# A change to a kernel

A Trainium2 kernel in raw Bass. Each change is traced through the code before it is run; then its result is given, and at the end why.

## The inputs

From the reference program:

~~~python
kernel_name = 'mk_macaron_d1_jaxref_r8_54efab'
_drawn_inputs = setup_inputs
def setup_inputs(seed: int=0):
    np.random.seed(seed)
    _w = jnp.asarray
    def _L0_attn_setup():
        import jax, jax.numpy as jnp
        import numpy as np
        B, S, D, H = (2, 256, 128, 16)
        HD = D // H
        def _rope_cos_sin(seq_len, head_dim, base=10000.0):
            i = jnp.arange(head_dim // 2, dtype=jnp.float32)
            theta = base ** (-2.0 * i / head_dim)
            m = jnp.arange(seq_len, dtype=jnp.float32)
            ang = jnp.outer(m, theta)
            return (jnp.cos(ang), jnp.sin(ang))
        def _apply_rope(x, cos, sin):
            xr = x[..., 0::2]
            xi = x[..., 1::2]
            c = cos[None, :, None, :]
            s = sin[None, :, None, :]
            out_r = xr * c - xi * s
            out_i = xr * s + xi * c
            return jnp.stack([out_r, out_i], axis=-1).reshape(x.shape)
        key = jax.random.key(seed)
        ks = jax.random.split(key, 7)
        sc = 1.0 / np.sqrt(D)
        return {'x': jax.random.normal(ks[0], (B, S, D), dtype=jnp.float32), 'wq_w': jax.random.normal(ks[1], (D, D), dtype=jnp.float32) * sc, 'wq_b': jax.random.normal(ks[2], (D,), dtype=jnp.float32) * 0.01, 'wk_w': jax.random.normal(ks[3], (D, D), dtype=jnp.float32) * sc, 'wk_b': jax.random.normal(ks[4], (D,), dtype=jnp.float32) * 0.01, 'wv_w': jax.random.normal(ks[5], (D, D), dtype=jnp.float32) * sc, 'wv_b': jax.random.normal(ks[6], (D,), dtype=jnp.float32) * 0.01}
    _L0_attn_in = _L0_attn_setup()
    def _L0_ffn_setup():
        import jax, jax.numpy as jnp
        import numpy as np
        key = jax.random.key(seed)
        k1, k2, k3, k4 = jax.random.split(key, 4)
        B, T, M = (4, 256, 128)
        E, F = (16, 512)
        x = jax.random.normal(k1, (B, T, M), dtype=jnp.float32) * 0.02
        Wg = jax.random.normal(k2, (M, E), dtype=jnp.float32) * 0.02
        w1 = jax.random.normal(k3, (E, M, F), dtype=jnp.float32) * 0.02
        w2 = jax.random.normal(k4, (E, F, M), dtype=jnp.float32) * 0.02
        return {'x': x, 'Wg': Wg, 'w1': w1, 'w2': w2}
    _L0_ffn_in = _L0_ffn_setup()
    _d = {'L0_attn_x': _L0_attn_in['x'], 'L0_attn_wq_w': _L0_attn_in['wq_w'], 'L0_attn_wq_b': _L0_attn_in['wq_b'], 'L0_attn_wk_w': _L0_attn_in['wk_w'], 'L0_attn_wk_b': _L0_attn_in['wk_b'], 'L0_attn_wv_w': _L0_attn_in['wv_w'], 'L0_attn_wv_b': _L0_attn_in['wv_b'], 'L0_ffn_Wg': _L0_ffn_in['Wg'], 'L0_ffn_w1': _L0_ffn_in['w1'], 'L0_ffn_w2': _L0_ffn_in['w2']}
    _x0 = _d['L0_attn_x']
    _d['L0_attn_x'] = jax.random.normal(jax.random.fold_in(jax.random.key(seed), 1), (8, 512, 128), dtype=_x0.dtype)
    del _x0
    return _d
def setup_inputs(seed=0):
    import zlib
    import numpy as np
    out = dict(_drawn_inputs(seed))
    spreads = {}
    factors = {'L0_attn_wq_b': 8.0,
     'L0_attn_wk_b': 8.0,
     'L0_attn_wv_b': 5.327,
     'L0_ffn_Wg': 8.0,
     'L0_ffn_w1': 8.0,
     'L0_ffn_w2': 8.0}
    for name, (base, spread) in spreads.items():
        noise = np.random.default_rng([zlib.crc32(name.encode()), seed]).standard_normal(out[name].shape)
        drawn = base * np.exp(spread * noise) if base else spread * noise
        out[name] = jnp.asarray(drawn.astype(out[name].dtype))
    for name, factor in factors.items():
        out[name] = (out[name] * factor).astype(out[name].dtype)
    return out
~~~

## The kernel

This version passes the check below. Parts that the changes do not touch are left out, as marked.

~~~python
from contextlib import ExitStack
import concourse.bass as bass
from concourse import mybir
ALU = mybir.AluOpType
ACT = mybir.ActivationFunctionType
AX = mybir.AxisListType
F32 = mybir.dt.float32
BF16 = mybir.dt.bfloat16
I32 = mybir.dt.int32
U32 = mybir.dt.uint32
P = 128
BATCH, SEQ, D = 8, 512, 128
TOKENS = BATCH * SEQ
TT = SEQ // P
EXPERTS, HID = 16, 512
CAP = TOKENS // EXPERTS
ST = CAP // P
FC = HID // P
ROW = D + 2 + EXPERTS
LOGITS = D + 2
EPS = 1e-5
NOWHERE = 1 << 20
UNROLL = 4
class Steps:
    def __init__(self, eng, sem, start=0):
        self.eng, self.sem, self.start, self.n = eng, sem, start, 0
    def did(self, instruction):
        instruction.then_inc(self.sem, 1)
# ... lines 29 to 35 stand in the diff
GROUPS = TILES // GROUP
TABLE = 2
NO_ROW = TOKENS
HEADS, HEAD_DIM = 16, 8
QUADS = HEADS // 4
# ... lines 41 to 49 left out
UNITS = 8
ALL_QUADS = BATCH * QUADS
# ... lines 52 to 57 stand in the diff
    with ExitStack() as ctx:
        def sb(name, shape, dt):
            return ctx.enter_context(nc.sbuf_tensor(name, shape, dt))
        def sem(name):
            return ctx.enter_context(nc.semaphore(name))
        y_rows = nc.dram_tensor("y_rows", (TOKENS + 1, D), F32).ap()
        slots = nc.dram_tensor("slots", (TOKENS, ROW), F32).ap()
# ... lines 65 to 67 left out
        iota_low = sb("iota_low", [P, EXPERTS], F32)
        numbers = sb("numbers", [P, TOKENS // P], I32)
# ... lines 70 to 75 left out
        stage = sb("stage", [P, STAGES, TT, ROW], F32)
        xn_t = sb("xn_t", [P, 2, SEQ], F32)
        minus_half = sb("minus_half", [P, TT], F32)
# ... lines 79 to 84 stand in the diff
        loc = sb("loc", [P, TT], F32)
        base = sb("base", [P, TT], F32)
        over = sb("over", [P, TT], F32)
        dest = sb("dest", [P, STAGES, TT], I32)
# ... lines 89 to 126 left out
        psum = ctx.enter_context(nc.psum_tensor("psum", [P, 8, 512], F32))
# ... lines 128 to 171 left out
        dispatched = [sem(f"dispatched{s}") for s in range(STAGES)]
        xn_t_placed = sem("xn_t_placed")
        xn_t_ready = sem("xn_t_ready")
        logits_ready = sem("logits_ready")
        below_ready = sem("below_ready")
# ... lines 177 to 183 stand in the diff
        slot_xn_ready = sem("slot_xn_ready")
        slot_xn_t_placed = sem("slot_xn_t_placed")
# ... lines 186 to 197 left out
        rope_sb = sb("rope_sb", [P, 2, SEQ], F32)
        x1_rows = sb("x1_rows", [P, 4, TT, D], F32)
        prep_y = sb("prep_y", [P, 2, TT, D], F32)
        prep_stats = sb("prep_stats", [P, TT, 6], F32)
        prep_moments = sb("prep_moments", [P, TT, 2], F32)
        prep_spread = sb("prep_spread", [P, TT], F32)
        prep_rstd = sb("prep_rstd", [P, TT], F32)
        prep_xn = sb("prep_xn", [P, TT, D], F32)
        prep_xn_t = sb("prep_xn_t", [P, SEQ], F32)
        proj = sb("proj", [P, 4, SEQ], F32)
        turned = sb("turned", [P, 2, SEQ], F32)
# ... lines 209 to 229 left out
        y_gathered = [sem(f"y_gathered{s}") for s in range(2)]
# ... lines 231 to 235 left out
        half_xn_ready = sem("half_xn_ready")
        half_placed = sem("half_placed")
        x1_ready = sem("x1_ready")
        y_weighed = sem("y_weighed")
        prep_stats_ready = sem("prep_stats_ready")
        prep_moments_ready = sem("prep_moments_ready")
        prep_rstd_ready = sem("prep_rstd_ready")
        prep_xn_ready = sem("prep_xn_ready")
        v_filled = sem("v_filled")
        ring_cleared = sem("ring_cleared")
        rope_step = sem("rope_step")
        roped = sem("roped")
# ... lines 248 to 252 left out
        quad_loaded = [sem(f"quad_loaded{g}") for g in range(QUADS)]
# ... lines 254 to 262 left out
        prep_placed = sem("prep_placed")
        prep_kept = sem("prep_kept")
# ... lines 265 to 273 left out
        def keep_array_busy(pe, count, bank):
            for _ in range(count):
                nc.tensor.matmul(psum[:, bank, 0:2 * P], counters[:, 0, :], counters[:, :, :].rearrange("p a b -> p (a b)"),
                                 start=True, stop=True)
# ... lines 278 to 441 left out
        def read_table(dve):
            table = psum[:, 6, 0:ST * TABLE * EXPERTS].rearrange("p (s i e) -> p s i e", s=ST, i=TABLE)
            dve.wait_ge(table_placed, GROUPS)
            nc.vector.tensor_copy(token_tile[:, :, :], table[:, :, 1, :]).then_inc(table_step, 1)
# ... lines 446 to 491 stand in the diff
                i = nc.tensor.transpose(psum[:, bank, t * P:(t + 1) * P], stage[:, s, t, 0:D], ident[:, :])
            i.then_inc(xn_t_placed, 1)
        def gate_logits(pe, r, s, bank):
# ... lines 495 to 499 left out
        def count_places(pe, r, bank):
            pe.wait_ge(onehot_ready, r + 1)
# ... lines 502 to 508 left out
            for t in range(TT):
                i = nc.tensor.matmul(psum[:, bank, 128:128 + EXPERTS], counters[:, 1, :], onehot[:, t, :],
                                     start=False, stop=t == TT - 1, skip_group_check=True)
            i.then_inc(place_ready, 1)
# ... lines 513 to 526 stand in the diff
                sp.wait_ge(w1_used, n - UNROLL + 1)
            sp.dma_start(w1_ring[:, k, :], w1[n % EXPERTS]).then_inc(w1_loaded[k], 16)
        def gather_slots(pool, n):
# ... lines 530 to 532 left out
            for s in range(ST):
                pool.indirect_dma_start(
                    out=slot_rows[:, k, s, 0:D], out_offset=None, in_=x[:, :],
                    in_offset=bass.IndirectOffsetOnAxis(ap=token_of[:, s, n:n + 1].bitcast(U32), axis=0),
                    bounds_check=TOKENS - 1, oob_is_err=False).then_inc(slots_gathered[k], 16)
# ... lines 538 to 542 left out
        def wait_slots(dve, n):
            k, turn = n % UNROLL, n % EXPERTS // UNROLL
# ... lines 545 to 548 left out
        def wait_rows(dve, n):
            k, turn = n % UNROLL, n % EXPERTS // UNROLL
# ... lines 551 to 752 left out
        RING_ORDER = ring_order()
        RING_AT = {item: at for at, item in enumerate(RING_ORDER)}
        def ring_bank(item):
            return 2 + 2 * (RING_AT[item] % 3)
        def wait_ring(pe, item):
            if RING_AT[item] >= 3:
                kind, q, j = RING_ORDER[RING_AT[item] - 3]
                pe.wait_ge(scores_used if kind == "scores" else max_used, q * UNITS + j + 1)
        def batch_bench(b):
# ... lines 762 to 776 stand in the diff
            for b in range(BATCH):
                uses = batch_bench(b)
                for g in range(QUADS):
                    q = b * QUADS + g
# ... lines 781 to 789 left out
        def bench_done(what):
            kind, n = what[:2]
# ... lines 792 to 795 left out
            if kind == "sums":
                return (sums_ready, n + 1) if n < ALL_PAIRS - 1 else (attended_ready, ALL_QUADS)
            if kind == "tokens":
                return xn_t_ready, n + 1
# ... lines 800 to 806 stand in the diff
        BENCH |= {("turn", 0): 2, ("v", 0): 7} | {("project", 0, c): 3 + c for c in range(4)}
        def wait_bench(pe, what):
            at = BENCH_ORDER.index((what, BENCH[what])) if (what, BENCH[what]) in BENCH_ORDER else 0
            for earlier, bank in reversed(BENCH_ORDER[:at]):
                if bank == BENCH[what]:
                    pe.wait_ge(*bench_done(earlier))
                    return
        def load_x1(sp, n):
            if n >= 4:
                sp.wait_ge(x2_ready, n - 3)
            sp.dma_start(x1_rows[:, n % 4, :, :], x[n * SEQ:(n + 1) * SEQ, :].rearrange("(t p) d -> p t d", p=P)
                         ).then_inc(x1_loaded[n % 4], 16)
        def gather_y_tile(pool, n, t, gathered):
            pool.indirect_dma_start(
# ... lines 821 to 831 stand in the diff
            for k in range(UNROLL):
                pool.wait_ge(y_written[k], 16 * (EXPERTS // UNROLL))
            for t in range(TT):
                gather_y_tile(pool, 0, t, half_gathered[t // 2])
        def wait_y(eng, n):
            eng.wait_ge(x1_loaded[n % 4], 16 * (n // 4 + 1))
            eng.wait_ge(y_gathered[n % 2], 16 * TT * (n // 2 + n % 2))
            eng.wait_ge(weights_ready, GROUPS)
            if n > 0:
                eng.wait_ge(x1_ready, n)
# ... lines 842 to 884 left out
        def keep_half_turned(act, h):
# ... lines 886 to 888 left out
            else:
                act.wait_ge(prep_placed, 1)
            return nc.scalar.copy(prep_xn_t[:, columns], psum[:, HALF_BANKS[h], columns])
        def rotate_placed(dve, c, side):
            at = 2 * c + side
            dve.wait_ge(prep_placed, 2 + at)
            nc.vector.scalar_tensor_tensor(proj[:, at, :], psum[:, BENCH["project", 0, at], :], bias_sb[:, at:at + 1],
                                           rope_sb[:, side, :], ALU.add, ALU.mult).then_inc(sides_rotated, 1)
        def add_rotated(dve, c):
# ... lines 898 to 938 stand in the diff
            pe.wait_ge(prep_xn_ready, n)
            wait_bench(pe, ("turn", n))
            for t in range(TT):
                i = nc.tensor.transpose(psum[:, BENCH["turn", n], t * P:(t + 1) * P], prep_xn[:, t, :], ident[:, :])
            i.then_inc(prep_placed, 1)
        def prep_keep_turned(act, n):
            act.wait_ge(prep_placed, n * PREPARED + 1)
            nc.scalar.copy(prep_xn_t[:, :], psum[:, BENCH["turn", n], :]).then_inc(prep_kept, 1)
        def project(pe, n, c):
            pe.wait_ge(prep_kept, kept_before(n) + 1)
            wait_bench(pe, ("project", n, c))
            w = (wq_sb, wk_sb)[c // 2][:, c % 2, :]
            nc.tensor.matmul(psum[:, BENCH["project", n, c], :], w, prep_xn_t[:, :], start=True, stop=True
                             ).then_inc(prep_placed, 1)
        def keep_projection(act, n, c):
            act.wait_ge(prep_placed, n * PREPARED + 2 + c)
            if n > 0:
                act.wait_ge(roped, (n - 1) * 2 + 1 + c // 2)
            nc.scalar.activation(proj[:, c, :], psum[:, BENCH["project", n, c], :], ACT.Identity,
                                 bias=bias_sb[:, c:c + 1]).then_inc(prep_kept, 1)
        def project_v(pe, n):
            pe.wait_ge(prep_kept, kept_before(n) + 1)
# ... lines 961 to 964 left out
            i.then_inc(prep_placed, 1)
        def keep_v(act, n):
            act.wait_ge(prep_placed, (n + 1) * PREPARED)
            if n >= 3:
# ... lines 969 to 982 stand in the diff
                eng.wait_ge(parts_written[c], n * 16 * PARTS)
            copy(parts[:, c, 0, :], turned[:, c, :]).then_inc(first_part_ready, 1)
        def take_rest(eng, unit, n, c):
            eng.wait_ge(first_part_ready, n * 2 + (c + 1))
            unit.tensor_tensor(turned[:, c, :], turned[:, c, :], parts[:, c, 0, :], ALU.subtract
                                    ).then_inc(rest_ready, 1)
        def keep_second_part(eng, copy, n, c):
            eng.wait_ge(rest_ready, n * 2 + (c + 1))
            copy(parts[:, c, 1, :], turned[:, c, :]).then_inc(second_part_ready, 1)
        def keep_third_part(eng, unit, n, c):
            eng.wait_ge(second_part_ready, n * 2 + (c + 1))
            unit.tensor_tensor(parts[:, c, 2, :], turned[:, c, :], parts[:, c, 1, :], ALU.subtract
                                    ).then_inc(parts_ready, 1)
        def split(eng, unit, n, c):
            keep_first_part(eng, unit.tensor_copy, n, c)
            take_rest(eng, unit, n, c)
            keep_second_part(eng, unit.tensor_copy, n, c)
            keep_third_part(eng, unit, n, c)
# ... lines 1001 to 1024 left out
        def fill_v(pool, q):
            n, g = divmod(q, QUADS)
            pool.wait_ge(prep_kept, kept_before(n + 1))
            if q >= QUADS:
                pool.wait_ge(o_placed, q - QUADS + 1)
            nc.gpsimd.tensor_tensor(
                v_ring[:, g, :, :, g % 2 * (HEAD_DIM + 1):g % 2 * (HEAD_DIM + 1) + HEAD_DIM],
                v_flat[:, n % 3, :, 32 * g:32 * g + 32].rearrange("p t (h d) -> p t h d", h=4),
                v_bias_sb[:, 32 * g:32 * g + 32].rearrange("p (h d) -> p h d", h=4).unsqueeze(1)
                .broadcast_to([P, TT, 4, HEAD_DIM]), ALU.add).then_inc(v_filled, 1)
# ... lines 1035 to 1053 left out
        def split_shift(pool, q):
            largest, parts_of = neg_max[:, q % 2, :, :], shift_parts[:, q % 2, :, :, :]
            pool.wait_ge(max_used, (q + 1) * UNITS)
            if q >= 2:
                pool.wait_ge(shift_placed, q - 1)
            nc.gpsimd.tensor_copy(parts_of[:, :, 0, :], largest).then_inc(shift_step, 1)
            pool.wait_ge(shift_step, q * 3 + 1)
            nc.gpsimd.tensor_tensor(shift_rest[:, :, :], largest, parts_of[:, :, 0, :], ALU.subtract
                                    ).then_inc(shift_step, 1)
            pool.wait_ge(shift_step, q * 3 + 2)
            nc.gpsimd.tensor_copy(parts_of[:, :, 1, :], shift_rest[:, :, :]).then_inc(shift_step, 1)
            pool.wait_ge(shift_step, q * 3 + 3)
            nc.gpsimd.tensor_tensor(parts_of[:, :, 2, :], shift_rest[:, :, :], parts_of[:, :, 1, :], ALU.subtract
                                    ).then_inc(shift_ready, 1)
# ... lines 1068 to 1070 left out
            nc.tensor.matmul(psum[0:2 * SHIFTS * UNITS, BENCH["shift", q], 0:P],
                             shift_parts[:, q % 2, :, :, :].rearrange("p a i j -> p (a i j)"), ident_bf[:, :],
                             start=True, stop=True).then_inc(shift_placed, 1)
# ... lines 1074 to 1127 left out
                i = nc.tensor.transpose(psum[:, BENCH["sums", pair], t * P:(t + 1) * P], out_t[:, t * P:(t + 1) * P],
                                        ident[:, :])
# ... lines 1130 to 1140 left out
        def invert_sums(dve, pair):
            dve.wait_ge(sums_ready, pair + 1)
            nc.vector.reciprocal(weight[:, pair % 2, :, :], sums_kept[:, pair % 2, :, HEAD_DIM::HEAD_DIM + 1]
                                 ).then_inc(weight_ready, 1)
        def divide(pool, pair):
            pool.wait_ge(weight_ready, pair + 1)
            if pair % 2 == 0 and pair > 0:
                pool.wait_ge(x2_ready, pair // 2)
            for odd in range(2):
                first = odd * (HEAD_DIM + 1)
                nc.gpsimd.tensor_tensor(
                    attended_of(2 * pair + odd),
                    sums_kept[:, pair % 2, :, first:first + HEAD_DIM].rearrange("p (t h) d -> p t h d", t=TT),
                    weight[:, pair % 2, :, odd].rearrange("p (t h) -> p t h", t=TT).unsqueeze(3)
                    .broadcast_to([P, TT, 4, HEAD_DIM]), ALU.mult).then_inc(attended_ready, 1)
# ... lines 1156 to 1168 left out
        def add_residual(eng, unit, b):
            s = b % 2
            eng.wait_ge(attended_ready, (b + 1) * QUADS)
            if b >= 2:
                eng.wait_ge(dispatched[s], 16 * TT * (b // 2))
            if b > 0:
                eng.wait_ge(x2_passed, b * 16)
            unit.tensor_tensor(stage[:, s, :, 0:D], x1_rows[:, b % 4, :, :], attended[:, :, :], ALU.add
                               ).then_inc(x2_ready, 1)
# ... lines 1178 to 1181 left out
        def pe_batch(pe, b):
            uses = batch_bench(b)
            for g in range(QUADS):
                q = b * QUADS + g
                for j in range(UNITS):
# ... lines 1187 to 1189 left out
                    if (g, j) in uses:
# ... lines 1191 to 1201 left out
                        else:
                            wait_bench(pe, uses[g, j])
                            bank = BENCH[uses[g, j]]
# ... lines 1205 to 1214 left out
        def act_batch(act, b):
            uses = batch_bench(b)
            for g in range(QUADS):
                q = b * QUADS + g
                for j in range(UNITS):
# ... lines 1220 to 1222 left out
                    if (g, j) in uses:
                        kind, n = uses[g, j][:2]
# ... lines 1225 to 1230 left out
                        elif kind == "project":
                            keep_projection(act, n, uses[g, j][2])
                        elif kind == "v":
                            keep_v(act, n)
# ... lines 1235 to 1284 stand in the diff
                if q + 3 < ALL_QUADS:
                    load_quad(sp, q + 3)
                if q + 1 < ALL_QUADS:
# ... lines 1288 to 1291 left out
                if g == 1:
                    if b > 0:
# ... lines 1294 to 1301 stand in the diff
        LAST_QUAD = ALL_QUADS - 1
        LAST_ROUTED = BATCH - 1
# ... lines 1304 to 1323 left out
        def _(sp):
# ... lines 1325 to 1335 left out
                    load_x1(sp, n // 2 - 2)
# ... lines 1337 to 1342 stand in the diff
            write_parts(sp, 1, 0)
# ... lines 1344 to 1346 left out
            for s in range(STAGES):
                sp.wait_ge(dispatched[s], 16 * TT * (BATCH // STAGES))
# ... lines 1349 to 1356 left out
        def _(pool):
# ... lines 1358 to 1387 left out
            take_rest(pool, nc.gpsimd, 1, 0)
            split_shift(pool, 0)
            keep_second_part(pool, nc.gpsimd.tensor_copy, 1, 0)
# ... lines 1391 to 1396 stand in the diff
            pool.wait_ge(x2_passed, 16 * BATCH)
            pool_experts(pool)
        @block.vector
        def _(dve):
            nc.vector.memset(averaging[:, :], 1.0 / P).then_inc(averaging_ready, 1)
            nc.vector.memset(carry[:, :], 0.0).then_inc(carried_clear, 1)
# ... lines 1403 to 1416 left out
            for g in range(0, GROUPS, 2):
                choose_group(dve, steps, g)
                choose_group(dve, steps, g + 1)
# ... lines 1420 to 1426 stand in the diff
            steps.did(add_half(dve, 0))
            steps.settle()
            measure_half(dve, steps, 0)
            add_half(dve, 1).then_inc(x1_ready, 1)
            dve.wait_ge(x1_ready, 1)
            measure_half(dve, steps, 1)
            normalize_half(dve, 0).then_inc(half_xn_ready, 1)
            normalize_half(dve, 1).then_inc(half_xn_ready, 1)
# ... lines 1435 to 1439 left out
            take_rest(dve, nc.vector, 0, 0)
            rotate_placed(dve, 1, 1)
            keep_third_part(dve, nc.vector, 0, 0)
# ... lines 1443 to 1449 stand in the diff
                    take_max(dve, q, j)
            attend_all(dve, dve_batch)
# ... lines 1452 to 1460 stand in the diff
            for dst, src in routing_constants:
# ... lines 1462 to 1468 left out
            keep_half_turned(act, 1).then_inc(prep_kept, 1)
# ... lines 1470 to 1486 left out
        def _(pe):
# ... lines 1488 to 1503 left out
            count_group(pe, 3)
# ... lines 1505 to 1518 stand in the diff
            prep_turn(pe, 1)
            for q in range(2):
                for j in range(UNITS):
                    max_pair(pe, q, j)
                    if (q, j) in ((0, 2), (0, 3), (0, 4), (0, 5)):
                        project(pe, 1, j - 2)
                    if (q, j) == (0, 6):
# ... lines 1526 to 1531 stand in the diff
            turn_sums(pe, ALL_PAIRS - 1)
            s = (BATCH - 1) % 2
            wait_bench(pe, ("tokens", BATCH - 1))
            turn_tokens(pe, LAST_ROUTED, s, BENCH["tokens", BATCH - 1])
            gate_logits(pe, LAST_ROUTED, s, BENCH["logits", BATCH - 1])
            wait_bench(pe, ("counts", BATCH - 1))
# ... lines 1538 to 1583 left out
~~~

## The check

Each version is built for the chip and then run in the instruction-level simulator with its race detector on. The run must end, and the outputs must be finite and agree with the reference within bounds. A version can fail by a data race, a semaphore race, a deadlock, NaN or inf, wrong values, a read of memory that it has not written, or a refusal by the build. The simulator fills memory that was never written with NaN and refuses most reads of bytes that still belong to an earlier tile. The race detector takes semaphore waits and drains, with what follows from them, as order. Queue order serves between TensorE's matmuls and transposes, except in the row-tile case below; on another engine it does not order a compute instruction's write after an earlier compute instruction's read, whatever the distance. It also counts as data races, when nothing orders them, two engines on one PSUM bank and 32-partition quadrant, reads included; two matmuls from different row tiles of one tiling mode into one bank and quadrant; and two Pool instructions in which different Q7 cores both read or both write the same 16 partitions, the cores being counted from each operand's start partition. A wait on an engine's compute instruction covers its earlier compute instructions. Most reads of SBUF or PSUM bytes last written under another tensor's name are refused, padding included.

## Change 1, to the kernel above

~~~diff
--- before.py
+++ after.py
@@ -29,7 +29,6 @@
         self.n += 1
     def settle(self):
         self.eng.wait_ge(self.sem, self.start + self.n)
-ROUTE_STEPS = 10
 STAGES = 2
 TILES = TOKENS // P
 GROUP = 8
@@ -52,6 +51,11 @@
 ALL_PAIRS = ALL_QUADS // 2
 PAIR_COLS = 2 * (HEAD_DIM + 1)
 PREPARED = 6
+SHIFT_AT = 3
+USES_AT = {"turn": 5, "project0": 6, "project1": 7, "project2": 20, "project3": 28, "v": 31,
+           "sums of before": 2, "sums": 24, "tokens": 12, "logits": 17, "counts": 21}
+STEPS_AT = {"measure first": 0, "measure second": 0, "aggregate": 0, "invert before": 2, "invert": 25,
+            "top": 17, "below": 17, "first": 18, "place": 21, "loc": 23}
 def macaron_block_kernel(nc, x, wq_t, wk_t, wv_t, qk_bias, v_bias, wg, w1, w2, rope, identity, count_mats,
                          expert_iota, token_number, out):
     SCALE = 1.0 / float(HEAD_DIM) ** 0.5
@@ -79,6 +83,7 @@
         top = sb("top", [P, TT], F32)
         tied = sb("tied", [P, TT, EXPERTS], F32)
         first = sb("first", [P, TT], F32)
+        apart = sb("apart", [P, TT, EXPERTS], F32)
         onehot = sb("onehot", [P, TT, EXPERTS], BF16)
         place = sb("place", [P, TT, EXPERTS], F32)
         carry = sb("carry", [P, EXPERTS], F32)
@@ -177,7 +182,17 @@
         onehot_ready = sem("onehot_ready")
         place_ready = sem("place_ready")
         route_ready = sem("route_ready")
-        route_step = sem("route_step")
+        top_ready = sem("top_ready")
+        tied_step = sem("tied_step")
+        tied_ready = sem("tied_ready")
+        first_ready = sem("first_ready")
+        apart_ready = sem("apart_ready")
+        base_ready = sem("base_ready")
+        placed = sem("placed")
+        carry_ready = sem("carry_ready")
+        masked = sem("masked")
+        loc_ready = sem("loc_ready")
+        aim_step = sem("aim_step")
         slot_stats_ready = sem("slot_stats_ready")
         slot_moments_ready = sem("slot_moments_ready")
         slot_rstd_ready = sem("slot_rstd_ready")
@@ -446,46 +461,59 @@
             dve.wait_ge(table_step, 1)
             nc.vector.scalar_tensor_tensor(token_of[:, :, :], token_tile[:, :, :], float(P), table[:, :, 0, :],
                                            ALU.mult, ALU.add).then_inc(table_ready, 1)
-        def choose(dve, steps, r, s, bank):
-            below = stage[:, s, :, LOGITS:]
-            logits = psum[:, bank, 0:TT * EXPERTS].rearrange("p (t e) -> p t e", e=EXPERTS)
+        def logits_of(bank):
+            return psum[:, bank, 0:TT * EXPERTS].rearrange("p (t e) -> p t e", e=EXPERTS)
+        def take_top(dve, r, bank):
             dve.wait_ge(logits_ready, r + 1)
-            steps.did(nc.vector.tensor_reduce(top[:, :], logits, AX.X, ALU.max))
-            steps.settle()
-            nc.vector.tensor_tensor(below, logits, top[:, :].unsqueeze(2).broadcast_to([P, TT, EXPERTS]),
-                                    ALU.subtract).then_inc(below_ready, 1)
-            dve.wait_ge(below_ready, r + 1)
-            steps.did(nc.vector.scalar_tensor_tensor(tied[:, :, :], below, 0.0,
-                                                     iota_low[:, :].unsqueeze(1).broadcast_to([P, TT, EXPERTS]),
-                                                     ALU.is_ge, ALU.mult))
-            steps.settle()
-            steps.did(nc.vector.tensor_reduce(first[:, :], tied[:, :, :], AX.X, ALU.min))
-            steps.settle()
-            nc.vector.tensor_tensor(onehot[:, :, :], iota_low[:, :].unsqueeze(1).broadcast_to([P, TT, EXPERTS]),
-                                    first[:, :].unsqueeze(2).broadcast_to([P, TT, EXPERTS]),
-                                    ALU.is_equal).then_inc(onehot_ready, 1)
-            steps.did(nc.vector.tensor_scalar(base[:, :], first[:, :], float(EXPERTS), float(CAP),
-                                              ALU.add, ALU.mult))
-        def route(dve, steps, r, s, bank, b):
+            nc.vector.tensor_reduce(top[:, :], logits_of(bank), AX.X, ALU.max).then_inc(top_ready, 1)
+        def keep_below(dve, r, s, bank):
+            dve.wait_ge(top_ready, r + 1)
+            nc.vector.tensor_tensor(stage[:, s, :, LOGITS:], logits_of(bank),
+                                    top[:, :].unsqueeze(2).broadcast_to([P, TT, EXPERTS]), ALU.subtract
+                                    ).then_inc(below_ready, 1)
+        def mark_tied(eng, unit, r, s):
+            eng.wait_ge(below_ready, r + 1)
+            unit.tensor_scalar(tied[:, :, :], stage[:, s, :, LOGITS:], 0.0, None, ALU.is_ge).then_inc(tied_step, 1)
+            eng.wait_ge(tied_step, r + 1)
+            unit.tensor_tensor(tied[:, :, :], tied[:, :, :], iota_low[:, :].unsqueeze(1).broadcast_to([P, TT, EXPERTS]),
+                               ALU.mult).then_inc(tied_ready, 1)
+        def take_first(dve, r):
+            dve.wait_ge(tied_ready, r + 1)
+            nc.vector.tensor_reduce(first[:, :], tied[:, :, :], AX.X, ALU.min).then_inc(first_ready, 1)
+        def mark_expert(eng, unit, r):
+            eng.wait_ge(first_ready, r + 1)
+            unit.tensor_tensor(apart[:, :, :], iota_low[:, :].unsqueeze(1).broadcast_to([P, TT, EXPERTS]),
+                               first[:, :].unsqueeze(2).broadcast_to([P, TT, EXPERTS]), ALU.subtract
+                               ).then_inc(apart_ready, 1)
+            eng.wait_ge(apart_ready, r + 1)
+            unit.tensor_scalar(onehot[:, :, :], apart[:, :, :], 0.0, None, ALU.is_equal).then_inc(onehot_ready, 1)
+            unit.tensor_scalar(base[:, :], first[:, :], float(EXPERTS), float(CAP), ALU.add, ALU.mult
+                               ).then_inc(base_ready, 1)
+        def take_places(dve, r, bank):
             earlier = psum[:, bank, 64:64 + TT * EXPERTS].rearrange("p (t e) -> p t e", e=EXPERTS)
-            total = psum[:, bank, 128:128 + EXPERTS]
             dve.wait_ge(place_ready, r + 1)
-            dve.wait_ge(onehot_ready, r + 1)
-            steps.did(nc.vector.tensor_tensor(place[:, :, :], earlier,
-                                              carry[:, :].unsqueeze(1).broadcast_to([P, TT, EXPERTS]), ALU.add))
-            steps.settle()
-            steps.did(nc.vector.tensor_tensor(place[:, :, :], place[:, :, :], onehot[:, :, :], ALU.mult))
-            steps.did(nc.vector.tensor_tensor(carry[:, :], total, carry[:, :], ALU.add))
-            steps.settle()
-            steps.did(nc.vector.tensor_reduce(loc[:, :], place[:, :, :], AX.X, ALU.add))
-            steps.settle()
-            steps.did(nc.vector.tensor_tensor(base[:, :], base[:, :], loc[:, :], ALU.add))
-            steps.did(nc.vector.tensor_scalar(over[:, :], loc[:, :], float(CAP), float(NOWHERE), ALU.is_ge, ALU.mult))
-            nc.vector.tensor_scalar(stage[:, s, :, D + 1], loc[:, :], float(CAP), 0.5, ALU.is_lt, ALU.mult)
-            steps.settle()
-            nc.vector.tensor_tensor(dest[:, s, :], base[:, :], over[:, :], ALU.add)
-            nc.vector.tensor_copy(stage[:, s, :, D].bitcast(I32),
-                                  numbers[:, b * TT:(b + 1) * TT]).then_inc(route_ready, 1)
+            dve.wait_ge(carry_ready, r + 1)
+            nc.vector.tensor_tensor(place[:, :, :], earlier,
+                                    carry[:, :].unsqueeze(1).broadcast_to([P, TT, EXPERTS]), ALU.add
+                                    ).then_inc(placed, 1)
+            dve.wait_ge(placed, r + 1)
+            nc.vector.tensor_tensor(carry[:, :], psum[:, bank, 128:128 + EXPERTS], carry[:, :], ALU.add
+                                    ).then_inc(carry_ready, 1)
+        def mask_places(eng, unit, r):
+            eng.wait_ge(placed, r + 1)
+            unit.tensor_tensor(place[:, :, :], place[:, :, :], onehot[:, :, :], ALU.mult).then_inc(masked, 1)
+        def take_loc(dve, r):
+            dve.wait_ge(masked, r + 1)
+            nc.vector.tensor_reduce(loc[:, :], place[:, :, :], AX.X, ALU.add).then_inc(loc_ready, 1)
+        def aim(eng, unit, r, s, b):
+            eng.wait_ge(loc_ready, r + 1)
+            unit.tensor_scalar(over[:, :], loc[:, :], float(CAP), float(NOWHERE), ALU.is_ge, ALU.mult)
+            eng.wait_ge(base_ready, r + 1)
+            unit.tensor_tensor(base[:, :], base[:, :], loc[:, :], ALU.add).then_inc(aim_step, 1)
+            unit.tensor_scalar(stage[:, s, :, D + 1], loc[:, :], float(CAP), 0.5, ALU.is_lt, ALU.mult)
+            unit.tensor_copy(stage[:, s, :, D].bitcast(I32), numbers[:, b * TT:(b + 1) * TT])
+            eng.wait_ge(aim_step, r + 1)
+            unit.tensor_tensor(dest[:, s, :], base[:, :], over[:, :], ALU.add).then_inc(route_ready, 1)
         def turn_tokens(pe, r, s, bank):
             pe.wait_ge(x2_ready, r + 1)
             for t in range(TT):
@@ -513,14 +541,17 @@
         def keep_turned(act, r, s, bank):
             act.wait_ge(xn_t_placed, r + 1)
             nc.scalar.copy(xn_t[:, s % 2, :], psum[:, bank, :]).then_inc(xn_t_ready, 1)
+        def scatter_token_tile(pool, r, s, t):
+            if t == 0:
+                pool.wait_ge(route_ready, r + 1)
+            pool.indirect_dma_start(
+                out=slots[:, :],
+                out_offset=bass.IndirectOffsetOnAxis(ap=dest[:, s, t:t + 1].bitcast(U32), axis=0),
+                in_=stage[:, s, t, :], in_offset=None, bounds_check=TOKENS - 1,
+                oob_is_err=False).then_inc(dispatched[s], 16)
         def scatter_tokens(pool, r, s):
-            pool.wait_ge(route_ready, r + 1)
             for t in range(TT):
-                pool.indirect_dma_start(
-                    out=slots[:, :],
-                    out_offset=bass.IndirectOffsetOnAxis(ap=dest[:, s, t:t + 1].bitcast(U32), axis=0),
-                    in_=stage[:, s, t, :], in_offset=None, bounds_check=TOKENS - 1,
-                    oob_is_err=False).then_inc(dispatched[s], 16)
+                scatter_token_tile(pool, r, s, t)
         def load_w1(sp, n):
             k = n % UNROLL
             if n >= UNROLL:
@@ -762,15 +793,18 @@
             uses = {}
             for g in range(QUADS):
                 if b * QUADS + g + 1 < ALL_QUADS:
-                    uses[g, 3] = ("shift", b * QUADS + g + 1)
-                if g % 2 == 0 and b * QUADS + g > 0:
-                    uses[g, 6 if g == 2 else 5] = ("sums", (b * QUADS + g) // 2 - 1)
+                    uses[g * UNITS + SHIFT_AT] = ("shift", b * QUADS + g + 1)
+            if b > 0:
+                uses[USES_AT["sums of before"]] = ("sums", 2 * b - 1)
+            uses[USES_AT["sums"]] = ("sums", 2 * b)
             if b + 2 < BATCH:
-                uses |= {(0, 7): ("turn", b + 2), (1, 0): ("project", b + 2, 0), (2, 0): ("project", b + 2, 1),
-                         (2, 7): ("project", b + 2, 2), (3, 0): ("project", b + 2, 3), (3, 4): ("v", b + 2)}
+                for c in range(4):
+                    uses[USES_AT["project%d" % c]] = ("project", b + 2, c)
+                uses |= {USES_AT["turn"]: ("turn", b + 2), USES_AT["v"]: ("v", b + 2)}
             if b > 0:
-                uses |= {(1, 4): ("tokens", b - 1), (1, 6): ("logits", b - 1), (2, 4): ("counts", b - 1)}
-            return uses
+                for kind in ("tokens", "logits", "counts"):
+                    uses[USES_AT[kind]] = (kind, b - 1)
+            return {divmod(at, UNITS): use for at, use in uses.items()}
         def bench_order():
             order = [(("turn", 1), 0)] + [(("project", 1, c), (c + 1) % 2) for c in range(4)] + [(("v", 1), 1)]
             order.append((("shift", 0), 0))
@@ -800,7 +834,7 @@
             if kind == "logits":
                 return below_ready, n + 1
             if kind == "counts":
-                return route_step, route_start(n) + 7
+                return carry_ready, n + 2
             return prep_kept, kept_before(n) + {"turn": 1, "project": 2 + what[-1], "v": PREPARED}[kind]
         BENCH_ORDER = bench_order()
         BENCH = dict(BENCH_ORDER)
@@ -821,11 +855,13 @@
                 out=prep_y[:, n % 2, t, :], out_offset=None, in_=y_rows[:, :],
                 in_offset=bass.IndirectOffsetOnAxis(ap=y_row_of[:, n * TT + t:n * TT + t + 1].bitcast(U32), axis=0),
                 bounds_check=TOKENS, oob_is_err=False).then_inc(gathered, 16)
+        def gather_y_next(pool, n, t):
+            if t == 0 and n >= 2:
+                pool.wait_ge(x1_ready, n - 1)
+            gather_y_tile(pool, n, t, y_gathered[n % 2])
         def gather_y(pool, n):
-            if n >= 2:
-                pool.wait_ge(x1_ready, n - 1)
             for t in range(TT):
-                gather_y_tile(pool, n, t, y_gathered[n % 2])
+                gather_y_next(pool, n, t)
         def gather_first_y(pool):
             pool.wait_ge(no_row_written, 16)
             pool.wait_ge(y_row_ready, GROUPS)
@@ -898,41 +934,48 @@
             dve.wait_ge(sides_rotated, 2 + 2 * c)
             nc.vector.tensor_tensor(turned[:, c, :], proj[:, 2 * c, :], proj[:, 2 * c + 1, :], ALU.add
                                     ).then_inc(roped, 1)
-        def add_y(pool, n):
+        def weigh_y(pool, n):
             wait_y(pool, n)
             nc.gpsimd.tensor_tensor(prep_y[:, n % 2, :, :], prep_y[:, n % 2, :, :],
                                     weight_of[:, n * TT:(n + 1) * TT].unsqueeze(2).broadcast_to([P, TT, D]), ALU.mult
                                     ).then_inc(y_weighed, 1)
+        def add_y(pool, n):
             pool.wait_ge(y_weighed, n - 1)
             nc.gpsimd.tensor_tensor(x1_rows[:, n % 4, :, :], x1_rows[:, n % 4, :, :], prep_y[:, n % 2, :, :], ALU.add
                                     ).then_inc(x1_ready, 1)
-        def prep_measure(dve, n):
-            dve.wait_ge(x1_ready, n + 1)
-            if n == 1:
-                dve.wait_ge(half_xn_ready, 2)
-            else:
-                dve.wait_ge(prep_xn_ready, n - 1)
-            for t in range(TT):
+        def prep_measure_half(dve, n, h):
+            if h == 0:
+                dve.wait_ge(x1_ready, n + 1)
+                if n == 1:
+                    dve.wait_ge(half_xn_ready, 2)
+                else:
+                    dve.wait_ge(prep_xn_ready, n - 1)
+            for t in (2 * h, 2 * h + 1):
                 i = nc.vector.bn_stats(prep_stats[:, t, :], x1_rows[:, n % 4, t, :])
             i.then_inc(prep_stats_ready, 1)
-            dve.wait_ge(prep_stats_ready, n * 2 - 1)
+        def prep_aggregate(dve, n):
+            dve.wait_ge(prep_stats_ready, n * 3 - 1)
             for t in range(TT):
                 i = nc.vector.bn_aggr(prep_moments[:, t, :], prep_stats[:, t, :])
             i.then_inc(prep_stats_ready, 1)
-            dve.wait_ge(prep_stats_ready, n * 2)
+            dve.wait_ge(prep_stats_ready, n * 3)
             nc.vector.tensor_scalar(prep_spread[:, :], prep_moments[:, :, 1], EPS, None, ALU.add
                                     ).then_inc(prep_moments_ready, 1)
         def prep_invert(pool, n):
             pool.wait_ge(prep_moments_ready, n)
             nc.gpsimd.tensor_tensor(prep_rstd[:, :], prep_spread[:, :], minus_half[:, :], ALU.pow
                                     ).then_inc(prep_rstd_ready, 1)
+        def prep_normalize_tile(eng, unit, n, t):
+            if t == 0:
+                eng.wait_ge(prep_rstd_ready, n)
+                eng.wait_ge(prep_placed, (n - 1) * PREPARED + 1)
+            i = unit.tensor_scalar(prep_xn[:, t, :], x1_rows[:, n % 4, t, :], prep_moments[:, t, 0:1],
+                                   prep_rstd[:, t:t + 1], ALU.subtract, ALU.mult)
+            if t == TT - 1:
+                i.then_inc(prep_xn_ready, 1)
         def prep_normalize(eng, unit, n):
-            eng.wait_ge(prep_rstd_ready, n)
-            eng.wait_ge(prep_placed, (n - 1) * PREPARED + 1)
             for t in range(TT):
-                i = unit.tensor_scalar(prep_xn[:, t, :], x1_rows[:, n % 4, t, :], prep_moments[:, t, 0:1],
-                                       prep_rstd[:, t:t + 1], ALU.subtract, ALU.mult)
-            i.then_inc(prep_xn_ready, 1)
+                prep_normalize_tile(eng, unit, n, t)
         def kept_before(n):
             return 0 if n == 0 else 2 + (n - 1) * PREPARED
         def prep_turn(pe, n):
@@ -969,14 +1012,18 @@
                 act.wait_ge(v_filled, (n - 2) * QUADS)
             nc.scalar.copy(v_flat[:, n % 3, :, :], psum[:, BENCH["v", n], :].rearrange("p (t d) -> p t d", t=TT)
                            ).then_inc(prep_kept, 1)
+        def rotate_by(eng, unit, n, c, side):
+            eng.wait_ge(prep_kept, kept_before(n) + 2 + 2 * c + side)
+            unit.tensor_tensor(proj[:, 2 * c + side, :], proj[:, 2 * c + side, :], rope_sb[:, side, :], ALU.mult
+                               ).then_inc(rope_step, 1)
+        def add_sides(eng, unit, n, c):
+            eng.wait_ge(rope_step, 2 * ((n - 1) * 2 + (c + 1)))
+            unit.tensor_tensor(turned[:, c, :], proj[:, 2 * c, :], proj[:, 2 * c + 1, :], ALU.add
+                               ).then_inc(roped, 1)
         def rotate(eng, unit, n, c):
-            eng.wait_ge(prep_kept, kept_before(n) + 3 + 2 * c)
-            unit.tensor_tensor(proj[:, 2 * c, :], proj[:, 2 * c, :], rope_sb[:, 0, :], ALU.mult)
-            unit.tensor_tensor(proj[:, 2 * c + 1, :], proj[:, 2 * c + 1, :], rope_sb[:, 1, :], ALU.mult
-                                    ).then_inc(rope_step, 1)
-            eng.wait_ge(rope_step, (n - 1) * 2 + (c + 1))
-            unit.tensor_tensor(turned[:, c, :], proj[:, 2 * c, :], proj[:, 2 * c + 1, :], ALU.add
-                                    ).then_inc(roped, 1)
+            rotate_by(eng, unit, n, c, 0)
+            rotate_by(eng, unit, n, c, 1)
+            add_sides(eng, unit, n, c)
         def keep_first_part(eng, copy, n, c):
             eng.wait_ge(roped, n * 2 + (c + 1))
             if n > 0:
@@ -1235,50 +1282,105 @@
                         elif kind == "tokens":
                             keep_turned(act, n, n % 2, BENCH[uses[g, j]])
         def dve_batch(dve, b):
-            uses = batch_bench(b)
             r = b - 1
             for g in range(QUADS):
                 q = b * QUADS + g
                 for j in range(UNITS):
+                    at = g * UNITS + j
                     if q + 2 < ALL_QUADS:
                         take_max(dve, q + 2, j)
-                    if (g, j) == (0, 0) and b + 2 < BATCH:
-                        prep_measure(dve, b + 2)
-                    if uses.get((g, j - 1), "?")[0] == "sums":
-                        invert_sums(dve, q // 2 - 1)
-                    if (g, j) == (1, 7) and b > 0:
-                        choose(dve, Steps(dve, route_step, route_start(r)), r, r % 2, BENCH["logits", r])
-                    if uses.get((g, j), "?")[0] == "counts":
-                        route(dve, Steps(dve, route_step, route_start(r) + 4), r, r % 2, BENCH["counts", r], r)
+                    if b > 0 and at == STEPS_AT["invert before"]:
+                        invert_sums(dve, 2 * b - 1)
+                    if at == STEPS_AT["invert"]:
+                        invert_sums(dve, 2 * b)
+                    if b + 2 < BATCH:
+                        if at == STEPS_AT["measure first"]:
+                            prep_measure_half(dve, b + 2, 0)
+                        if at == STEPS_AT["measure second"]:
+                            prep_measure_half(dve, b + 2, 1)
+                        if at == STEPS_AT["aggregate"]:
+                            prep_aggregate(dve, b + 2)
+                    if b > 0:
+                        if at == STEPS_AT["top"]:
+                            take_top(dve, r, BENCH["logits", r])
+                        if at == STEPS_AT["below"]:
+                            keep_below(dve, r, r % 2, BENCH["logits", r])
+                        if at == STEPS_AT["first"]:
+                            take_first(dve, r)
+                        if at == STEPS_AT["place"]:
+                            take_places(dve, r, BENCH["counts", r])
+                        if at == STEPS_AT["loc"]:
+                            take_loc(dve, r)
         def pool_batch(pool, b):
-            r = b - 1
-            for g in range(QUADS):
-                q = b * QUADS + g
-                if q + 1 < ALL_QUADS:
-                    split_shift(pool, q + 1)
-                if QUADS <= q + 3 < ALL_QUADS:
-                    fill_v(pool, q + 3)
-                if g == 0:
-                    if b + 2 < BATCH:
-                        prep_invert(pool, b + 2)
-                        prep_normalize(pool, nc.gpsimd, b + 2)
-                    if b > 0:
-                        divide(pool, q // 2 - 1)
-                        add_residual(pool, nc.gpsimd, r)
-                    if 2 <= b < BATCH - 1:
-                        scatter_tokens(pool, r - 1, (r - 1) % 2)
-                if g == 1:
-                    if b + 3 < BATCH:
-                        gather_y(pool, b + 3)
-                    if b + 3 < BATCH:
-                        add_y(pool, b + 3)
-                if g == 3:
-                    divide(pool, q // 2 - 1)
-                if g >= 2 and b + 2 < BATCH:
-                    rotate(pool, nc.gpsimd, b + 2, g - 2)
-                    split(pool, nc.gpsimd, b + 2, g - 2)
-                if g == 3 and b + 2 >= BATCH:
-                    scatter_tokens(pool, r, r % 2)
+            q, r = b * QUADS, b - 1
+            split_shift(pool, q + 1)
+            if b + 2 < BATCH:
+                prep_invert(pool, b + 2)
+                prep_normalize_tile(pool, nc.gpsimd, b + 2, 0)
+                prep_normalize_tile(pool, nc.gpsimd, b + 2, 1)
+                prep_normalize_tile(pool, nc.gpsimd, b + 2, 2)
+                prep_normalize_tile(pool, nc.gpsimd, b + 2, 3)
+            if b > 0:
+                fill_v(pool, q + 3)
+                divide(pool, 2 * b - 1)
+                add_residual(pool, nc.gpsimd, r)
+            if b + 3 < BATCH:
+                gather_y_next(pool, b + 3, 0)
+            split_shift(pool, q + 2)
+            if b + 3 < BATCH:
+                gather_y_next(pool, b + 3, 1)
+                gather_y_next(pool, b + 3, 2)
+                gather_y_next(pool, b + 3, 3)
+            if b + 1 < BATCH:
+                fill_v(pool, q + 4)
+            if 2 <= b < BATCH - 1:
+                scatter_token_tile(pool, r - 1, (r - 1) % 2, 0)
+            if b + 3 < BATCH:
+                weigh_y(pool, b + 3)
+            if 2 <= b < BATCH - 1:
+                scatter_token_tile(pool, r - 1, (r - 1) % 2, 1)
+            if b + 3 < BATCH:
+                add_y(pool, b + 3)
+            if 2 <= b < BATCH - 1:
+                scatter_token_tile(pool, r - 1, (r - 1) % 2, 2)
+                scatter_token_tile(pool, r - 1, (r - 1) % 2, 3)
+            split_shift(pool, q + 3)
+            if b > 0:
+                mark_tied(pool, nc.gpsimd, r, r % 2)
+                mark_expert(pool, nc.gpsimd, r)
+            if b + 1 < BATCH:
+                fill_v(pool, q + 5)
+            if b + 2 < BATCH:
+                rotate_by(pool, nc.gpsimd, b + 2, 0, 0)
+                rotate_by(pool, nc.gpsimd, b + 2, 0, 1)
+                add_sides(pool, nc.gpsimd, b + 2, 0)
+            if b > 0:
+                mask_places(pool, nc.gpsimd, r)
+            if b + 2 < BATCH:
+                keep_first_part(pool, nc.gpsimd.tensor_copy, b + 2, 0)
+                take_rest(pool, nc.gpsimd, b + 2, 0)
+                keep_second_part(pool, nc.gpsimd.tensor_copy, b + 2, 0)
+                keep_third_part(pool, nc.gpsimd, b + 2, 0)
+            if b + 1 < BATCH:
+                split_shift(pool, q + 4)
+            if b > 0:
+                aim(pool, nc.gpsimd, r, r % 2, r)
+            divide(pool, 2 * b)
+            if b + 1 < BATCH:
+                fill_v(pool, q + 6)
+            if b + 2 < BATCH:
+                rotate_by(pool, nc.gpsimd, b + 2, 1, 0)
+                rotate_by(pool, nc.gpsimd, b + 2, 1, 1)
+                add_sides(pool, nc.gpsimd, b + 2, 1)
+                keep_first_part(pool, nc.gpsimd.tensor_copy, b + 2, 1)
+                take_rest(pool, nc.gpsimd, b + 2, 1)
+                keep_second_part(pool, nc.gpsimd.tensor_copy, b + 2, 1)
+                keep_third_part(pool, nc.gpsimd, b + 2, 1)
+            if b + 2 >= BATCH:
+                scatter_token_tile(pool, r, r % 2, 0)
+                scatter_token_tile(pool, r, r % 2, 1)
+                scatter_token_tile(pool, r, r % 2, 2)
+                scatter_token_tile(pool, r, r % 2, 3)
         def sp_batch(sp, b):
             for g in range(QUADS):
                 q = b * QUADS + g
@@ -1294,8 +1396,6 @@
                         pass_x2(sp, b - 1)
                     if b + 3 < BATCH:
                         load_x1(sp, b + 3)
-        def route_start(r):
-            return r * ROUTE_STEPS + 1
         def attend_all(eng, body):
             for b in range(BATCH):
                 body(eng, b)
@@ -1337,6 +1437,7 @@
             sp.wait_ge(ring_cleared, 2)
             write_parts(sp, 0, 0)
             load_side(sp, 0, 0)
+            sp.wait_ge(quad_loaded[0], 64)
             for q in (1, 2):
                 load_quad(sp, q)
             load_shift_side(sp, 0, 0)
@@ -1391,6 +1492,7 @@
             keep_third_part(pool, nc.gpsimd, 1, 0)
             rotate(pool, nc.gpsimd, 1, 1)
             split(pool, nc.gpsimd, 1, 1)
+            weigh_y(pool, 2)
             add_y(pool, 2)
             attend_all(pool, pool_batch)
             scatter_tokens(pool, LAST_ROUTED, LAST_ROUTED % 2)
@@ -1420,7 +1522,7 @@
                 place_group(dve, steps, g)
                 place_group(dve, steps, g + 1)
             read_table(dve)
-            nc.vector.memset(carry[:, :], 0.0).then_inc(route_step, 1)
+            nc.vector.memset(carry[:, :], 0.0).then_inc(carry_ready, 1)
             nc.vector.tensor_copy(ident_bf[:, :], ident[:, :])
             dve_experts(dve, 0)
             steps = Steps(dve, half_step)
@@ -1443,7 +1545,9 @@
             add_rotated(dve, 1)
             split(dve, nc.vector, 0, 1)
             add_first_y(dve, 1)
-            prep_measure(dve, 1)
+            prep_measure_half(dve, 1, 0)
+            prep_measure_half(dve, 1, 1)
+            prep_aggregate(dve, 1)
             prep_normalize(dve, nc.vector, 1)
             for q in range(2):
                 for j in range(UNITS):
@@ -1452,9 +1556,15 @@
             divide_last(dve, ALL_PAIRS - 1)
             add_residual(dve, nc.vector, BATCH - 1)
             s = (BATCH - 1) % 2
-            steps = Steps(dve, route_step, route_start(LAST_ROUTED))
-            choose(dve, steps, LAST_ROUTED, s, BENCH["logits", BATCH - 1])
-            route(dve, steps, LAST_ROUTED, s, BENCH["counts", BATCH - 1], BATCH - 1)
+            take_top(dve, LAST_ROUTED, BENCH["logits", BATCH - 1])
+            keep_below(dve, LAST_ROUTED, s, BENCH["logits", BATCH - 1])
+            mark_tied(dve, nc.vector, LAST_ROUTED, s)
+            take_first(dve, LAST_ROUTED)
+            mark_expert(dve, nc.vector, LAST_ROUTED)
+            take_places(dve, LAST_ROUTED, BENCH["counts", BATCH - 1])
+            mask_places(dve, nc.vector, LAST_ROUTED)
+            take_loc(dve, LAST_ROUTED)
+            aim(dve, nc.vector, LAST_ROUTED, s, BATCH - 1)
             dve_experts(dve, 1)
         @block.scalar
         def _(act):
@@ -1505,14 +1615,14 @@
             add_to_table(pe, 2)
             add_to_table(pe, 3)
             pe_experts(pe, 0)
-            keep_array_busy(pe, 100, 0)
+            keep_array_busy(pe, 112, 0)
             pe.wait_ge(weights_loaded, 16 * len(attention_constants))
             turn_half(pe, 0).then_inc(half_placed, 1)
             turn_half(pe, 1).then_inc(prep_placed, 1)
             for c in range(4):
                 project(pe, 0, c)
             project_v(pe, 0)
-            keep_array_busy(pe, 70, 0)
+            keep_array_busy(pe, 115, 0)
             pe.wait_ge(ring_cleared, 2)
             pe.wait_ge(prep_kept, kept_before(1))
             pe.wait_ge(sides_rotated, 4)
@@ -1526,6 +1636,9 @@
                         project_v(pe, 1)
                     if (q, j) == (1, 1):
                         turn_shift(pe, 0)
+                        pe.wait_ge(prep_kept, kept_before(2))
+                    if q == 1 and j > 0:
+                        keep_array_busy(pe, 4, 1)
             attend_all(pe, pe_batch)
             for half in range(2):
                 weigh(pe, LAST_QUAD, TT - 1, half)
~~~

### Trace

1. The diff, in order.
- `ROUTE_STEPS` goes. Slot tables `SHIFT_AT`, `USES_AT`, `STEPS_AT` arrive.
- `apart` is a new SBUF tile, 4*16*4 = 256 bytes per partition.
- `route_step` gives way to eleven semaphores.
- `choose`/`route` become `take_top` to `aim`, partly on Pool.
- `scatter_tokens` and `gather_y` are cut into tiles.
- `batch_bench` and `bench_done("counts")` change.
- `add_y`, `prep_measure`, `prep_normalize` and `rotate` are split. `prep_stats_ready` rises 3 per n and `rope_step` 4 per n.
- `dve_batch` and `pool_batch` are reordered.
- SP gains a wait on `quad_loaded[0]`.
- The DVE tail uses the new functions.
- PE gets more filler, some of it into bank 1, and a wait on `prep_kept`.

2. Names and space. `apart` is written by `mark_expert` before its only read, after `apart_ready`. Semaphores grow by ten net; the total cannot be formed from the printed lines. No printed line still uses `route_step` or `route_start`.

3. Is any new Pool operand illegal? `tied`, `stage`, `iota_low`, `first`, `apart`, `onehot`, `base`, `place`, `loc`, `over`, `dest` and `numbers` are all SBUF. The PSUM reads (`logits_of(bank)`, `earlier`, the total) stay in `take_top`, `keep_below` and `take_places`, on DVE, with one PSUM input each. Every Pool operand starts at partition 0, so the Q7 cores keep their own partitions.

4. Values. `(below >= 0) * iota_low` is now two instructions and gives the same numbers. `iota_low - first == 0` is exact for small integers, so `onehot` is unchanged. `dest` stays below 2^24, exact in fp32.

5. Same-engine reads after writes. The Trainium skill's Vector engine page says the DRAIN does not make one safe. `top` is read after `top_ready` r+1, `tied` after `tied_step`, `apart` after `apart_ready`. `carry` is read after `carry_ready` r+1 (the memset gives 1, for r=0), and `place` after `placed` and `masked`. In `aim`, `over` comes before the `aim_step` instruction, so waiting on that covers both `over` and `base`. `onehot` in `mask_places` is covered by `placed`, from `place_ready`, from PE's wait on `onehot_ready`. All are ordered.

6. Writes after reads across rounds.
- `first`: `take_first(r)` waits `tied_ready`, a Pool instruction after `mark_expert(r-1)`.
- `tied`: Pool waited `first_ready` of r-1.
- `loc`: `take_loc(r)` waits `masked` r+1, after `aim(r-1)` on Pool.
- `onehot`: Pool's earlier wait on `placed` r implies PE finished `count_places(r-1)`.
- `place`: DVE's wait on `place_ready` r+1 traces to `mark_expert(r)`, issued after `aim(r-1)` waited `loc_ready` r, so DVE's own read is done.
- `over` and `base` on Pool: many later self-waits, such as `shift_step`, cover the `dest` instruction.

7. Does the last round, r=7 on DVE, race with Pool's `aim(6)` on `base`, `over`, `loc` or `aim_step`? `add_residual(dve, 7)` waits `attended_ready` 32. That needs both increments of Pool's `divide(14)`, which stands after `aim(6)`. So every Pool routing write and increment is complete, and a wait such as `tied_step` >= 8 needs DVE's own increment on top of Pool's seven. No race.

8. `stage` and `dest` reuse. The scatters run 0..4 at b=2..6, then 5 at the end of b=6, 6 at b=7 and 7 last. `add_residual(5)` at b=6 needs `dispatched[1]` 128, from scatters 1 and 3. `add_residual(6)` needs `dispatched[0]` 192, from 0, 2 and 4. All are issued earlier. `route_ready` now sits on the last instruction of `aim`, so it covers both stage columns.

9. Counts. Statistics: n=1 gives 1, 2, then waits of 2 and 3; n=2 waits 5 and 6. Rope: n=1 waits 2 and 4; n=2 waits 6 and 8; n=7 ends at 28. `rotate_by` waits `kept_before(n)` + 2..5, matching project 0..3. `turned` is overwritten after a `rope_step` self-wait that covers the earlier `keep_third_part`. `weigh_y(3)` makes `y_weighed` 2 and `add_y(3)` waits 2.

10. Can a middle batch, b=3, deadlock? Slots run 0..31. PE reads shift q+2 at 11; Pool's `split_shift(q+2)` needs maxima from DVE slots 0..7. PE's shift at 19 needs `split_shift(q+3)`, which stands before `mark_tied` and needs DVE slot 15. DVE at 17 sends `below_ready`, Pool sends `tied_ready`, DVE at 18 sends `first_ready`, Pool sends `onehot_ready`, PE counts at 21, DVE takes places at 21, Pool masks, DVE takes loc at 23. Pool's `split_shift(q+4)` needs DVE slots 16..23 and serves PE at 27; nothing before it needs PE past 23. `fill_v(q+5)` needs `o_placed` 4b+2, and the tail's two-unit lag puts that near slot 17. `divide(2b)` needs sums at 24 and the inversion at 25. No cycle.

11. First and last batches. At b=0 there are no sums-before, routing or `fill_v(3)` calls, as before. At b=7, `split_shift` stops at 31 and `fill_v` at 31.

12. Is "sums of before" at slot 2 too early? The tail's final `weigh(LAST_QUAD, TT - 1, half)` calls suggest the last weighing falls in units 0 and 1 of the next quad, leaving slot 2 just behind. The copy into `out_t` and its place within the slot are in lines left out. This stays a risk.

13. Bench banks. The allocator's lines are left out; `wait_bench` takes the predecessor from `BENCH_ORDER`. For counts, `carry_ready` n+2 follows both PSUM reads. For logits, `below_ready` is the last read.

14. Does the filler in bank 1 collide? The printed order gives v 1 bank 1 and shift 0 bank 0. `pe.wait_ge(prep_kept, kept_before(2))` is 8, reached by `keep_v(1)`, and stands at (1,1) before the first filler. The reader is finished, and later writers are TensorE in queue order. By the Trainium skill's PSUM page a `first_mm` matmul clears the whole bank's bits on the quadrants it writes; no group is open there.

15. SP waits `quad_loaded[0]` for 64, four DMAs. Who issues the second side is in lines left out. If fewer than four DMAs precede it, SP hangs; nothing printed shows that.

16. Weighing up: no printed line gives a failure. The riskiest new access is DVE's write of `base` in the last round against Pool's `aim(6)`, closed by `eng.wait_ge(attended_ready, (b + 1) * QUADS)`. What remains is a hang from the slot 2 sums or the 64 count. The forecast is a pass.

Verdict before the run: it passes the check (chance of passing: 79 in 100).

### Result

The version was refused by the build.

~~~text
AssertionError: tensor_tensor on nc.gpsimd: an integer add needs in0, in1 and out of one dtype, got dt.float32, dt.float32 and dt.int32 (neuron-cc: NCC_EBIR028 "Integer TensorTensor operation add requires matching dtypes for all operands"); convert first, or use nc.vector.tensor_tensor
  line 1497, in _: attend_all(pool, pool_batch)
  line 1401, in attend_all: body(eng, b)
  line 1367, in pool_batch: aim(pool, nc.gpsimd, r, r % 2, r)
  line 516, in aim: unit.tensor_tensor(dest[:, s, :], base[:, :], over[:, :], ALU.add).then_inc(route_ready, 1)
~~~

## Trying a fix

The build refuses `unit.tensor_tensor(dest[:, s, :], base[:, :], over[:, :], ALU.add)` in `aim`: `base` and `over` are the two dt.float32 inputs, `dest` is the dt.int32 output, and an integer add on Pool needs one dtype for all three. In `route` the same add ran on `nc.vector`. The change set the fault off by passing `nc.gpsimd` as `unit` in `pool_batch`. A repair can add in fp32, then convert. The sum can go into `over`, which has no later reader except the conversion. The copy needs its own wait on the add, so `aim_step` rises twice per round, with waits at 2r + 1 and 2r + 2. Returning only this add to DVE would undo part of the move. No other printed Pool add mixes fp32 inputs with an integer output.

~~~diff
--- before.py
+++ after.py
@@ -513,6 +513,8 @@
             unit.tensor_scalar(stage[:, s, :, D + 1], loc[:, :], float(CAP), 0.5, ALU.is_lt, ALU.mult)
             unit.tensor_copy(stage[:, s, :, D].bitcast(I32), numbers[:, b * TT:(b + 1) * TT])
-            eng.wait_ge(aim_step, r + 1)
-            unit.tensor_tensor(dest[:, s, :], base[:, :], over[:, :], ALU.add).then_inc(route_ready, 1)
+            eng.wait_ge(aim_step, 2 * r + 1)
+            unit.tensor_tensor(over[:, :], base[:, :], over[:, :], ALU.add).then_inc(aim_step, 1)
+            eng.wait_ge(aim_step, 2 * r + 2)
+            unit.tensor_copy(dest[:, s, :], over[:, :]).then_inc(route_ready, 1)
         def turn_tokens(pe, r, s, bank):
             pe.wait_ge(x2_ready, r + 1)
~~~

The add is now fp32 throughout, and the int32 conversion is a copy of whole numbers below 2^24. Rounds 0 to 6 leave `aim_step` at 14; the last round on DVE waits 15 and 16 after `attended_ready` has ordered Pool's work. `route_ready` stays on the last instruction, so it covers `dest` and both stage columns. No tile or semaphore is added. The remaining risk is a hang or race in the reordered slots that the refused build hid. Chance of passing: 77 in 100.

The patched version passed the check.

The run confirms that the build takes the fp32 add followed by a copy into `dest`, and that the reordered slots neither hang nor race in the check; it does not show the patched version on a chip. The patch cures the fault. Its second `aim_step` wait is needed, because the copy reads what the add wrote. It gives up the fused add and conversion for one more instruction a round, and keeps the whole move to Pool.

## Why change 1 failed

The rule that decides the case comes from the message: an integer `tensor_tensor` add on Pool takes one dtype throughout. The Trainium skill's GPSIMD page describes such an add, with all three operands of one 32-bit integer dtype, as exact, and says that the ordinary path computes in fp32. Before the change the engine protected the line, since DVE issued the add. The last round's `aim` runs on DVE, so the rule for Pool does not apply to it.

On a chip. The build refuses this version, so no program exists and nothing reaches a chip.

The trace in hindsight. Step 3 went wrong. It asked "Is any new Pool operand illegal?" and answered with memory space and start partitions: "Every Pool operand starts at partition 0". It listed `dest` beside `base` and `over` without comparing dtypes, although the printed declarations show them. The Pool page's passage on exact integer adds made the dtypes of a Pool add worth checking, though the refusal itself is known from the message. Step 16 carried the error on: its "no printed line gives a failure" is false, because the last line of `aim` is printed and is the line that the build refuses.

Step 4 wrote that `dest` "stays below 2^24, exact in fp32". That is right about the value and says nothing about the instruction's legality. The semaphore counts in steps 8 and 9 agree with the code. The suspicions in steps 12 and 15, slot 2 and the count of 64, are in lines that the repair leaves alone, and the patched version passed with them.

To carry over. When an elementwise instruction moves from the Vector engine to Pool, write down the dtype of each input and of the output beside its operation. An integer `tensor_tensor` add on Pool needs one dtype for both inputs and the output, so an add of two fp32 inputs into an int32 output is refused by the build, even where the values are exact.
